# A change to a kernel

A Trainium2 kernel in raw Bass. Each change is traced through the code before it is run; then its result is given, and at the end why.

## The inputs

From the reference program:

~~~python
kernel_name = 'mk_flamingo_gated_d1_seqx_r4_d8d570'
~~~

The reference program's inputs, by name, type and shape:

~~~text
x: float32 [32, 256, 256]
ctx_1024: float32 [32, 77, 256]
mask_BxS2_if0: int32 [32, 77]
g_xattn: float32 [1]
g_ffn: float32 [1]
L0_xattn_W: float32 [256, 256]
L0_xattn_b: float32 [256]
L0_ffn_w_in: float32 [1024, 256]
L0_ffn_w_out: float32 [256, 512]
L0_ffn_w1: float32 [1024, 256]
L0_ffn_w2: float32 [8, 256, 512]
L0_ffn_wg: float32 [2, 256]
L0_ffn_we: float32 [8, 256]
L0_ffn_gb: float32 [2]
L0_ffn_eb: float32 [8]
~~~

## The kernel

This version passes the check below. Parts that the changes do not touch are left out, as marked.

~~~python
from contextlib import ExitStack
import concourse.bass as bass
from concourse import mybir
F = mybir.dt.float32
R = mybir.dt.float32r
BF = mybir.dt.bfloat16
I32 = mybir.dt.int32
ALU = mybir.AluOpType
ACT = mybir.ActivationFunctionType
AX = mybir.AxisListType.X
P = 128
NB, S, D, K = 32, 256, 256, 77
# ... lines 13 to 16 left out
NE = 8
# ... lines 18 to 21 left out
NT = NB * S
NC = 12
NTILE = 76
NG = NTILE // 4
NPAD = 96
NCH = NB // 2
MK0 = 19
DCON = {n: i + 1 for i, n in enumerate(
    "idb ks0 kb0 ones rec pre_zero pre zero_row va_zero va_one wgh0 lb0 tgh brow pbias crow kcol".split())}
GCON = {n: i + 7 for i, n in enumerate("ident caus cauT upb kint fold foldb".split())}
ROUTES = [(4 * c - 4, 8, c) for c in range(1, NCH - 2, 2)] + [(4 * c, 4, c) for c in (NCH - 2, NCH - 1)]
R_EXP1, R_EXP2, R_RANK, R_SCAT = 3, 6, 20, 30
def route_pieces(r):
    return R_SCAT + ROUTES[r][1]
def scatters_before(r):
    return sum(j for _, j, _ in ROUTES[:r])
# ... lines 38 to 54 stand in the diff
                for slot, name, k in stages:
                    slots[slot].append((name, b, k))
        if i % 2 == 1:
            put(i - 4, ((2, "logits", 0), (5, "logitsT", 0)))
# ... lines 59 to 65 stand in the diff
            slots[3].append(("kv", 0, 0))
        if i % 2 == 1 and i + 1 < NB:
            slots[11].append(("kv", i // 2 + 1, 0))
        if i % 2 == 0 and i + 2 < NB:
            slots[8].append(("load_kv", i // 2 + 1, 0))
        for slot in range(12):
# ... lines 72 to 75 left out
            if slot == 3 and i + 2 < NB:
                order.append(("load_x", i + 2, 0))
            while at["ffn"] < (12 * (i - 5) + slot - 9) // 2 * 2:
                order.append(("ffn", at["ffn"] // 24, at["ffn"] % 24))
# ... lines 80 to 96 stand in the diff
        order.append(("ffn", at["ffn"] // 24, at["ffn"] % 24))
        at["ffn"] += 1
        n += 1
        if at["r"] == len(ROUTES) - 1 and at["k"] > R_RANK + 3 or at["r"] == len(ROUTES):
# ... lines 101 to 127 stand in the diff
        def freed(use):
            kind, n, k = use
            return {
# ... lines 131 to 140 left out
        def take(ring, *use):
            first, count, wide = {"P": (0, 2, 2), "S": (4, 2, 1), "F": (6, 2, 1), "B": (0, 8, 1)}[ring]
# ... lines 143 to 148 left out
        def sbs(c):
            def sb(name, shape, dt=F):
                return c.enter_context(nc.sbuf_tensor(name, shape, dt))
            return sb
        sb = sbs(ctx)
# ... lines 154 to 160 stand in the diff
        tg = sb("tg", [P, 3])
        used = {}
        def carve(rows, shape, of=w2a):
# ... lines 164 to 170 left out
            letters = "abcde"[0:len(shape)]
            return v.rearrange("p (" + " ".join(letters) + ") -> p " + " ".join(letters),
# ... lines 173 to 178 stand in the diff
        mhalf = sb("mhalf", [P, 2])
        mkT = sb("mkT", [K, NB], I32)
        pbias = sb("pbias", [K, NB])
# ... lines 182 to 191 stand in the diff
        wgh = sb("wgh", [P, 2, P], R)
        pad = sb("pad", [P, NB, K], BF)
        first = sb("first", [P, 2, K], BF)
        kf = carve(P, [2 * G, K], af)
# ... lines 196 to 206 left out
        mr = sb("mr", [P, 2, 2])
# ... lines 208 to 213 left out
        mT = carve(32, [2, S])
        OT = carve(P, [4, S], af)
        rden = sb("rden", [P, 2, H])
# ... lines 217 to 232 stand in the diff
        io = sb("io", [P, 64])
        gm = sb("gm", [P, 8, 2])
# ... lines 235 to 254 left out
        OHR = sb("OHR", [P, 8, NC])
        rec = sb("rec", [P, 8, 4])
        slot = sb("slot", [P, 8], I32)
        stage = Pt[:, :, :].rearrange("p h s -> p (h s)")
        pre = OHR[:, :, :].rearrange("p a c -> p (a c)")
        mk_s = [v.bitcast(I32).rearrange("p (b k) -> p b k", k=K) for v in (
            af[:, 4736:4736 + MK0 * K], gf[:, :, :].rearrange("p a n -> p (a n)")[:, 0:(NB - MK0) * K])]
        own = x1[96:KR, :, :, :].rearrange("r a t d -> r (a t d)")[:, 0:2 * H * K]
        win_s = stage[:, 0:2048].rearrange("p (c n) -> p c n", c=2)
        wout_s = stage[:, 2048:3072].rearrange("p (c n) -> p c n", c=4)
# ... lines 265 to 282 stand in the diff
        uu2 = sb("uu2", [P, 512])
# ... lines 284 to 306 stand in the diff
            e.dma_start(gx[:, 0:1], A["g_xattn"].partition_broadcast(P)).then_inc(s["cst"], 16)
            e.dma_start(gx[:, 1:2], A["g_ffn"].partition_broadcast(P)).then_inc(s["cst"], 16)
            e.dma_start(wgf[:, :, 0:2], A["wgT"].rearrange("(c p) n -> p c n", p=P)).then_inc(s["cst"], 16)
            e.dma_start(wgf[:, :, 2:10], A["weT"].rearrange("(c p) n -> p c n", p=P)).then_inc(s["cst"], 16)
            e.dma_start(io[:, :], A["io12"].partition_broadcast(P)).then_inc(s["cst"], 16)
            for n in range(2):
                e.dma_start(mk_s[n], A["mask_BxS2_if0"][MK0 * n:(MK0, NB)[n], :].partition_broadcast(P)).then_inc(
                    s["mk"], 16)
            e.dma_start(win_s, A["winT"].rearrange("(c p) n -> p c n", p=P)).then_inc(s["w0"], 16)
            e.dma_start(wout_s, A["woutT"].rearrange("(c p) n -> p c n", p=P)).then_inc(s["w1"], 16)
            e.dma_start(wt_s, A["WT"].rearrange("(c p) n -> p c n", p=P)).then_inc(s["w2"], 16)
# ... lines 318 to 332 stand in the diff
                    at = e.value_load(ti[0:1, k:k + 1], min_val=0, max_val=(NC * NT) // P + NTILE - 1)
                    e.dma_start(rt[:, k, :], tab.rearrange("(k p) c -> k p c", p=P)[bass.ds(at, 1), :, :].rearrange(
                        "o p c -> (o p) c")).then_inc(chunks(c)[0], 16)
            for stage_, b, k in order:
                h = b % 2
                if stage_ == "load_x":
                    if b >= 2:
                        e.wait_ge(s["xn"], b - 1)
                    e.dma_start(xt[:, h, :, :], A["x"][b].rearrange("(t p) d -> p t d", p=P)).then_inc(
# ... lines 342 to 389 left out
                elif stage_ == "ffn" and k in (19, 23):
                    hb = (k - 16) // 4
                    n = 2 * b + hb
                    e.wait_ge(s["res"], n + 1)
                    e.dma_start(y[n * S:(n + 1) * S, D:2 * D].rearrange("(t p) d -> p t d", p=P), res[:, hb, :, :]).then_inc(
                        s[f"yr{hb}"], 16)
                elif stage_ == "weights":
                    e.wait_ge(s["dcon"], DCON["lb0"])
                    e.dma_start(lbias[0:2, :], A["L0_ffn_gb"].rearrange("(n a) -> n a", a=1)).then_inc(s["lb"], 16)
                    e.dma_start(lbias[2:10, :], A["L0_ffn_eb"].rearrange("(n a) -> n a", a=1)).then_inc(s["lb"], 16)
                    e.wait_ge(s["dcon"], DCON["zero_row"])
                    e.dma_start(y[NT:NT + 1, :], res[0:1, 0, :, :].rearrange("p t d -> p (t d)")).then_inc(s["clr"], 16)
                elif stage_ == "clear":
# ... lines 403 to 413 stand in the diff
                    e.wait_ge(s["ti"], 1)
                    e.wait_ge(s["scat"], 16 * (NT // P))
# ... lines 416 to 422 stand in the diff
            for o in range(8):
                e.wait_ge(s[f"o{o}"], 16 * len(range(o, NTILE, 8)))
        def tensor(e):
            for stage_, b, k in order:
                h = b % 2
                g, ks = b % G, (b // G) % 2
                if stage_ == "xT":
                    bk, (sem, v) = take("S", "xT", b, 0)
# ... lines 431 to 444 left out
                    bk, (sem, v) = take("P", "mm", b, k)
# ... lines 446 to 457 left out
                    bk, (sem, v) = take("S", "mT", b, 0)
# ... lines 459 to 472 left out
                    pair, (sem, v) = take("P", "sc", b, k)
# ... lines 474 to 484 left out
                    bk, (sem, v) = take("S", "val", b, k)
# ... lines 486 to 497 left out
                    bk, (sem, v) = take("P", "O", b, 0)
# ... lines 499 to 504 left out
                    bk, (sem, v) = take("S", "aT", b, 0)
# ... lines 506 to 513 left out
                    bk, (sem, v) = take("S", "pj", b, 0)
# ... lines 515 to 527 left out
                    bk, (sem, v) = take("S", "x2T", b, 0)
# ... lines 529 to 537 left out
                    bk, (sem, v) = take("S", "lg", c, 0)
# ... lines 539 to 550 left out
                    bk, (sem, v) = take("S", "lgt", c, 0)
# ... lines 552 to 558 left out
                elif stage_ == "ffn" and k < 16:
                    fc, part = k // 4, k % 4
                    half = part // 2
# ... lines 562 to 575 left out
                elif stage_ == "ffn":
# ... lines 577 to 585 left out
                    for t in range(2):
                        at = hb * S + t * P
# ... lines 588 to 592 left out
                elif stage_ == "route" and k == R_RANK:
                    J = ROUTES[b][1]
# ... lines 595 to 626 left out
                if stage_ == "load_x" and b == 0:
                    ffn_ring = "F"
# ... lines 629 to 635 stand in the diff
                        m = e.transpose(o[:, cc, t * P:(t + 1) * P], yt[c % 3][:, 2 * t2 + t, cc * P:(cc + 1) * P], ident[:, :])
                m.then_inc(s["z"], 1)
            def hidden(c, fc):
# ... lines 639 to 645 stand in the diff
                    n = 0
                    for cc in range(2):
                        for w, x in ((w1h, z2h), (w1h, z2l), (w1l, z2h)):
                            m = e.matmul(bk[:, :], w[:, cc, off:off + P], x[:, c % 2, cc, :], start=n == 0, stop=n == 5)
                            n += 1
                    m.then_inc(s[name], 1)
            def experts(c, t):
# ... lines 653 to 660 stand in the diff
                    e.wait_ge(sem, v)
                    o = bk[:, :].rearrange("p (h d) -> p h d", h=2)
                    for fc in range(4):
                        if t == 0 and n == 0:
                            e.wait_ge(s["gl2"], 4 * c + fc + 1)
# ... lines 666 to 674 left out
            for c in range(-1, NG):
                for k in range(4):
                    if c + 1 < NG:
                        hidden(c + 1, k)
                    if c + 2 < NG and k in (1, 2):
                        trans(c + 2, k - 1)
                    if 0 <= c:
                        experts(c, k)
# ... lines 683 to 688 stand in the diff
                    e.wait_ge(s[f"kf{h}"], 16 * (b // 2 + 1))
                    if b >= 1:
                        e.wait_ge(s[f"kb{1 - h}"], 64 * ((b - 1) // 2 + 1))
                        e.wait_ge(s[f"kd{1 - h}"], 96 * ((b - 1) // 2 + 1))
                    e.activation(khi[:, :, :], kf[:, :, :], ACT.Copy).then_inc(s["khi"], 1)
                elif stage_ == "norm":
                    e.wait_ge(s["nm"], b + 1)
# ... lines 696 to 714 left out
                elif stage_ == "scores":
# ... lines 716 to 721 left out
                    e.activation(Pt[0:K, 4 * k:4 * k + 4, :].rearrange("k (n j) t -> k n (j t)", n=2),
                                 bank_of["sc", b, k][0:K, :, :], ACT.Exp,
                                 bias=pbias[:, b:b + 1], scale=0.25).then_inc(s["P"], 1)
# ... lines 725 to 766 left out
                elif stage_ == "route" and k == R_EXP1:
                    J = ROUTES[b][1]
                    e.wait_ge(s["rdif"], b + 1)
                    e.activation(ng[:, 0:J], ng[:, 0:J], ACT.Exp).then_inc(s["re1"], 1)
                elif stage_ == "route" and k == R_EXP2:
                    J = ROUTES[b][1]
                    e.wait_ge(s["rsub"], b + 1)
                    e.activation(e8[:, 0:2 * J, :], e8[:, 0:2 * J, :], ACT.Exp).then_inc(s["re2"], 1)
                elif stage_ == "weights":
                    e.wait_ge(s["own"], 16)
                    e.wait_ge(s["dcon"], DCON["ks0"])
                    for n in range(2):
                        e.activation(Kst[96:KR, n, :, :, :, :].rearrange("r j q a k -> r (j q a k)"), own, ACT.Copy).then_inc(s["ks1"], 1)
                    e.wait_ge(s["dcon"], DCON["wgh0"])
                    e.activation(wgh[:, :, 0:10], wgf[:, :, :], ACT.Copy).then_inc(s["sh"], 1)
                    e.wait_ge(s["w2"], 16)
                    e.activation(wth[:, :, :], wt_s, ACT.Copy).then_inc(s["sh"], 1)
                    e.wait_ge(s["w0"], 16)
# ... lines 785 to 806 stand in the diff
                    e.wait_ge(s["hb2"], 4 * (c - 1))
                e.activation(z2h[:, c % 2, :, t2 * S:(t2 + 1) * S], bank_of["z", c, t2][:, :].rearrange(
                    "p (c t) -> p c t", c=2), ACT.Copy).then_inc(s["z2h"], 1)
            def hidden(c, fc):
# ... lines 811 to 814 left out
                e.activation(tt2[:, :], bank_of["ha2", c, fc][:, :], ACT.Tanh, scale=0.5).then_inc(s["t2"], 1)
                e.wait_ge(s["f2"], n + 1)
# ... lines 817 to 831 stand in the diff
            def moments(src, n, b):
                for t in range(2):
                    i = e.bn_stats(st[:, n, t, :], src[:, t, :])
# ... lines 835 to 841 left out
            def route(r):
                t0, J, c = ROUTES[r]
# ... lines 844 to 859 left out
                    chain[0] = (s[sem], nonlocal_count[0] if value is None else value)
                def after():
                    e.wait_ge(*chain[0])
                after()
                if r == 0:
                    e.wait_ge(s["clr"], 80)
                step(e.tensor_tensor(gm[:, 0:J, 1], g1, g0, ALU.is_gt))
                yield
                step(e.tensor_tensor(dd[:, 0:J], g1, g0, ALU.subtract))
                yield
                after()
                step(e.scalar_tensor_tensor(ng[:, 0:J], dd[:, 0:J], -1.0, dd[:, 0:J], ALU.mult, ALU.min), "rdif", r + 1)
# ... lines 872 to 951 left out
                    step(e.scalar_tensor_tensor(lh[:, :, n, :], by8(r_), 0.5, by8(e_), op, ALU.mult))
                    yield
# ... lines 954 to 959 stand in the diff
            e.memset(Kst[0:96, :, :, :, :, :].bitcast(F), 0.0).then_inc(s["dcon"], 1)
            e.memset(Kbd[:, :, :, :, :, :].bitcast(F), 0.0).then_inc(s["dcon"], 1)
            e.memset(onesb[:, :], 1.0)
            e.memset(carry[:, 0, :], 0.0).then_inc(s["dcon"], 1)
# ... lines 964 to 969 stand in the diff
            e.wait_ge(s["dcon"], DCON["va_zero"])
            e.memset(Vau[:, :, :, :, 16:17], 1.0).then_inc(s["dcon"], 1)
            e.memset(wgh[:, :, :].bitcast(F), 0.0).then_inc(s["dcon"], 1)
            e.memset(lbias[:, :], 0.0).then_inc(s["dcon"], 1)
            e.wait_ge(s["cst"], 16 * 7)
            e.wait_ge(s["tg"], 1)
            e.tensor_scalar(tg[:, 2:3], tg[:, 1:2], 0.5, None, ALU.mult).then_inc(s["dcon"], 1)
            e.tensor_scalar(brow[:, :], brow[:, :], tg[:, 0:1], None, ALU.mult).then_inc(s["dcon"], 1)
            e.tensor_scalar(pbias[:, :], mkT[:, :], 1.0, NEGB, ALU.is_equal, ALU.mult).then_inc(s["dcon"], 1)
# ... lines 979 to 981 left out
            e.tensor_copy(kcol[:, :], kint[:, :]).then_inc(s["dcon"], 1)
            routing = None
            for stage_, b, k in order:
# ... lines 985 to 1035 left out
                    e.scalar_tensor_tensor(x1[:, b % 5, :, :], bank_of["pj", b, 0][:, :].rearrange("p (t n) -> p t n", t=2),
                                           tg[:, 0:1], x1[:, b % 5, :, :], ALU.mult, ALU.add).then_inc(s["x1"], 1)
# ... lines 1038 to 1058 left out
                elif stage_ == "ffn" and k < 16:
# ... lines 1060 to 1065 left out
                    elif part == 3:
# ... lines 1067 to 1069 left out
                        if n >= 2:
                            e.wait_ge(s["gl"], n - 1)
                        e.tensor_tensor(gf[:, n % 2, :], tt[:, n % 2, :], bank_of["hb", b, fc][:, :], ALU.mult).then_inc(s["f"], 1)
                elif stage_ == "ffn" and k in (19, 23):
                    hb = (k - 16) // 4
                    n = 2 * b + hb
                    e.wait_ge(s["so"], n + 1)
                    e.wait_ge(s["x1"], n + 1)
                    if n == 0:
                        e.wait_ge(s["clr"], 80)
                    if b >= 1:
                        e.wait_ge(s[f"yr{hb}"], 16 * b)
                    e.scalar_tensor_tensor(res[:, hb, :, :], bank_of["so", b, hb][:, :].rearrange("p (t n) -> p t n", t=2),
                                           tg[:, 2:3], x1[:, n % 5, :, :], ALU.mult, ALU.add).then_inc(s["res"], 1)
                elif stage_ == "route":
# ... lines 1085 to 1087 left out
                elif stage_ == "weights":
                    for n, (lo, src, hi) in enumerate(((wgh[:, :, 10:20], wgf[:, :, :], wgh[:, :, 0:10]),
                                                       (wtl[:, :, :], wt_s, wth[:, :, :]), (winl[:, :, :], win_s, winh[:, :, :]),
# ... lines 1091 to 1112 stand in the diff
                    e.wait_ge(s["hb2"], 4 * (c - 1))
                at = slice(t2 * S, (t2 + 1) * S)
                low(z2l[:, c % 2, :, at], ("z", c, t2), z2h[:, c % 2, :, at]).then_inc(s["z2l"], 1)
            def hidden(c, fc):
                n = 4 * c + fc
                e.wait_ge(s["t2"], n + 1)
                if n:
                    e.wait_ge(s["f2"], n)
                e.scalar_tensor_tensor(uu2[:, :], tt2[:, :], 1.0, bank_of["ha2", c, fc][:, :], ALU.add, ALU.mult).then_inc(s["u2"], 1)
                e.wait_ge(s["u2"], n + 1)
                e.wait_ge(s["hb2"], n + 1)
                if n >= 2:
                    e.wait_ge(s["gl2"], n - 1)
                e.tensor_tensor(gf2[:, fc % 2, :], uu2[:, :], bank_of["hb2", c, fc][:, :], ALU.mult).then_inc(s["f2"], 1)
# ... lines 1127 to 1132 stand in the diff
                    e.wait_ge(s[f"ly{c % 3}{t // 2}"], 32 * (c // 3 + 1))
                for n in range(2):
# ... lines 1135 to 1137 left out
                        e.wait_ge(s["acc1"], 2 * k + 1)
                    e.scalar_tensor_tensor(ot[:, o, :], v[:, 0, :], rt[:, k, 1 + n:2 + n],
                                           ot[:, o, :] if n else yt[c % 3][:, t, D:2 * D], ALU.mult, ALU.add).then_inc(s["acc0"], 1)
# ... lines 1141 to 1155 stand in the diff
                        experts(c, k)
        def tiles(e, k):
            if k == 0:
                e.wait_ge(s["T1"], 1)
                e.tensor_scalar(nti[:, 0, :], bank_of["T1", 0, 0][0:NC, 0:P], float(P - 1), None, ALU.add).then_inc(s["nt"], 1)
# ... lines 1161 to 1181 left out
            else:
                o = bank_of["T3", 0, 0]
                e.wait_ge(s["T3"], 1)
                e.wait_ge(s["pj"], NB)
                e.tensor_copy(ti[:, :], o[0:1, 0:NTILE]).then_inc(s["ti"], 1)
                e.tensor_copy(ei[:, :, 0], o[0:1, P:P + NTILE]).then_inc(s["ei"], 1)
                e.tensor_scalar(ei[:, :, 1], o[0:1, 2 * P:2 * P + NTILE], 1.0, None, ALU.add).then_inc(s["ei"], 1)
        def gpsimd(e):
            def gather(c, t):
# ... lines 1191 to 1196 stand in the diff
                    e.wait_ge(s[("xn", "n2")[n]], b)
                e.tensor_scalar(ve[:, n, :], mv[:, n, :, 1], EPS, None, ALU.add).then_inc(s[f"ve{n}"], 1)
                e.wait_ge(s[f"ve{n}"], b + 1)
                e.tensor_tensor(rs[:, n, :], ve[:, n, :], mhalf[:, :], ALU.pow).then_inc(s[f"rs{n}"], 1)
            e.memset(ident[:, :], 0.0).then_inc(s["gcon"], 1)
            e.memset(caus[:, :], 0.0).then_inc(s["gcon"], 1)
            e.memset(cauT[:, :], 0.0).then_inc(s["gcon"], 1)
            e.memset(upb[:, :], 1.0).then_inc(s["gcon"], 1)
# ... lines 1205 to 1207 left out
            e.affine_select(out=ident[:, :], in_=ident[:, :], compare_op=ALU.not_equal, fill=1.0, base=0,
                            pattern=[[-1, P]], channel_multiplier=1).then_inc(s["gcon"], 1)
            e.affine_select(out=caus[:, :], in_=caus[:, :], compare_op=ALU.is_ge, fill=NEG, base=0,
                            pattern=[[-1, K]], channel_multiplier=1).then_inc(s["gcon"], 1)
            e.affine_select(out=cauT[:, :], in_=cauT[:, :], compare_op=ALU.is_ge, fill=NEGP, base=0,
                            pattern=[[1, K]], channel_multiplier=-1).then_inc(s["gcon"], 1)
            e.affine_select(out=upb[:, :], in_=upb[:, :], compare_op=ALU.is_ge, fill=0.0, base=-1,
                            pattern=[[1, P]], channel_multiplier=-1).then_inc(s["gcon"], 1)
            e.iota(kint[:, :], pattern=[[0, 1]], base=0, channel_multiplier=1).then_inc(s["gcon"], 1)
            for n in range(2):
                if n:
                    e.wait_ge(s["gcon"], GCON["fold"])
                e.affine_select(out=fold[:, :], in_=fold[:, :], compare_op=ALU.not_equal, fill=1.0, base=-10 * n,
                                pattern=[[-1, 10]], channel_multiplier=1).then_inc(s["gcon"], 1)
            for stage_, b, k in order:
# ... lines 1223 to 1229 left out
                    e.tensor_copy(Vau[:, h, :, :, 0:16], vf[:, :, :].rearrange("k g (h d) -> k g h d", h=H)).then_inc(s["vau"], 1)
# ... lines 1231 to 1235 left out
                    e.tensor_tensor(mr[:, 0, :], mv[:, 0, :, 0], rs[:, 0, :], ALU.mult).then_inc(s["mr"], 1)
                    e.wait_ge(s["mr"], b + 1)
                    e.tensor_scalar(mr[:, 1, :], mr[:, 0, :], -1.0, None, ALU.mult).then_inc(s["nm"], 1)
# ... lines 1239 to 1244 left out
                    e.tensor_tensor(first[:, h, :], pad[:, b, :], caus[:, :], ALU.add).then_inc(s["first"], 1)
# ... lines 1246 to 1253 left out
                elif stage_ == "ffn":
                    fc, part = k // 4, k % 4
                    if 1 <= fc < 5 and part == 1:
                        n = 4 * b + fc - 1
                        e.wait_ge(s["gh"], n + 1)
                        e.tensor_tensor(gl[:, fc - 1, :], gf[:, n % 2, :], gh[:, fc - 1, :].bitcast(F), ALU.subtract).then_inc(s["gl"], 1)
                elif stage_ == "route":
                    t0, J, _ = ROUTES[b]
                    j = k - R_SCAT
                    if j == 0:
                        if b == 0:
                            e.wait_ge(s["dcon"], DCON["rec"])
                        else:
# ... lines 1267 to 1273 stand in the diff
                            e.wait_ge(s["clr"], 80)
# ... lines 1275 to 1294 stand in the diff
                if c >= 2 and fc == 0:
# ... lines 1296 to 1309 stand in the diff
                        e.indirect_dma_start(out.rearrange("b s d -> (b s) d"),
                                             bass.IndirectOffsetOnAxis(ap=rt[:, k, 0:1].bitcast(I32), axis=0), ot[:, k % 8, :],
                                             None, bounds_check=NT - 1, oob_is_err=False).then_inc(s[f"o{k % 8}"], 16)
                        if c + 3 < NG:
                            if t == 0:
                                e.wait_ge(*chunks(c + 3))
# ... lines 1316 to 1358 left out
~~~

## The check

Each version is built for the chip and then run in the instruction-level simulator with its race detector on. The run must end, and the outputs must be finite and agree with the reference within bounds. A version can fail by a data race, a semaphore race, a deadlock, NaN or inf, wrong values, a read of memory that it has not written, or a refusal by the build. The simulator fills memory that was never written with NaN and refuses most reads of bytes that still belong to an earlier tile.

## Change 1, to the kernel above

~~~diff
--- before.py
+++ after.py
@@ -38,17 +38,18 @@
 def phase_one():
     order = []
     at = {"ffn": 0, "r": 0, "k": 0}
+    held = len(ROUTES) - 2
     logits = set()
     def route():
         r = at["r"]
-        if r < len(ROUTES) and ROUTES[r][2] in logits:
+        if r < len(ROUTES) and ROUTES[r][2] in logits and not (r == held and at["k"] >= R_SCAT):
             order.append(("route", r, at["k"]))
             at["k"] += 1
             if at["k"] == route_pieces(r):
                 at["r"], at["k"] = r + 1, 0
     order += [("load_x", 0, 0), ("load_x", 1, 0), ("load_kv", 0, 0), ("own", 0, 0), ("moments", 0, 0),
               ("masks", 0, 0)]
-    for i in range(NB + 4):
+    for i in range(NB + 3):
         slots = [[] for _ in range(12)]
         def put(b, stages):
             if 0 <= b < NB:
@@ -59,7 +60,8 @@
         put(i - 2, ((1, "scores", 0), (3, "scores", 1), (5, "scores", 2), (5, "values", 0), (7, "scores", 3), (8, "values", 1),
                     (11, "load_x1", 0), (11, "att", 0)))
         put(i - 1, ((0, "max", 0), (2, "max", 1), (4, "max", 2), (6, "max", 3), (9, "maxT", 0)))
-        put(i - 3, ((2, "bias", 0), (1, "attT", 0), (4, "proj", 0), (7, "norm2", 0), (10, "x2T", 0)))
+        put(i - 3, ((2, "bias", 0), (1, "attT", 0), (4, "proj", 0), (7, "norm2", 0), (10, "x2T", 0)) if i < NB + 2 else
+            ((1, "bias", 0), (1, "attT", 0), (3, "proj", 0), (5, "norm2", 0), (7, "x2T", 0), (9, "logits", 0), (10, "logitsT", 0)))
         put(i, ((2, "norm", 0), (7, "xT", 0), (10, "queries", 0)))
         put(i + 1, ((8, "moments", 0),))
         if i == 0:
@@ -80,17 +82,18 @@
                 at["ffn"] += 1
                 for _ in range(1 if i < NB - 1 else 3):
                     route()
-            x = 12 * (i - NB - 2) + slot - 6
-            if 0 <= x < 2 * NE:
-                order.append(("split_w2", x, 0))
+            if i == NB + 2 and slot == 4:
+                held = None
+            if i == NB + 2 and 5 <= slot < 9:
+                order.append(("split", slot - 5, 0))
         if i == NB + 1:
-            order.append(("load_w2", 0, 0))
+            order.append(("load_w", 0, 0))
         if i == 0:
             order.append(("weights", 0, 0))
         if 1 <= i < 5:
             order.append(("clear", i - 1, 0))
     order.append(("phase_two", 0, 0))
-    n, k = 0, 0
+    n, w, k = 0, 4, 0
     while at["ffn"] < 24 * NCH:
         for _ in range(3):
             route()
@@ -101,27 +104,31 @@
             if n % 2 == 0 and k < 3:
                 order.append(("tiles", 0, k))
                 k += 1
+            elif k == 3 and w < 14:
+                order.append(("split", w, 0))
+                w += 1
     while at["r"] < len(ROUTES):
         route()
     order += [("tiles", 0, x) for x in range(k, 3)]
     order.append(("gather", 0, 0))
     order.append(("records", 0, 0))
-    return order
+    return order, list(range(w, 2 * NE + 4))
 def build(nc, A, out):
     ctx = ExitStack()
     with ctx:
-        order = phase_one()
+        order, left = phase_one()
         names = (
             "xT mm mTp sc val O aT pj x2T lg lgt ha hb so rank T1 T2 T3 z ha2 hb2 ex "
             "tg khi xn xTh mT P ks1 OT aTh x2h lgT t gh re1 re2 sh wh z2h t2 gh2 "
             "dcon klo mom0 mom1 xTl pad mx mhi mlo rden att aTl x1 n2 x2l LG u f res sl rv rdif rsub rcc roh rslot rrec "
             "nt en tk ti ei wl z2l u2 f2 acc0 acc1 "
-            "gcon vau first xb ve0 ve1 rs0 rs1 mr nm gl tok w2p gl2 "
+            "gcon vau first xb ve0 ve1 rs0 rs1 mr nm gl tok ix gl2 "
             "cst lb w0 w1 w2 own mk kf0 kf1 vf0 vf1 kd0 kd1 kb0 kb1 xi0 xi1 xr0 xr1 xr2 xr3 xr4 xs0 xs1 "
-            "mt0 mt1 yn0 yn1 yr0 yr1 clr scat rc0 rc1 rc2 rc3 rc4 wb0 wb1 wb2 wb3 wb4 wb5 "
+            "zz00 zz01 zz10 zz11 mt0 mt1 yn0 yn1 yr0 yr1 clr scat rc0 rc1 rc2 rc3 rc4 wb0 wb1 wb2 wb3 wb4 wb5 "
             "ly00 ly01 ly10 ly11 ly20 ly21 o0 o1 o2 o3 o4 o5 o6 o7")
         s = {n: ctx.enter_context(nc.semaphore("s_" + n)) for n in names.split()}
         y = nc.dram_tensor("y_dram", (NT + 1, 2 * D), F, kind="Internal").ap()
+        y2 = y.rearrange("n (k d) -> (n k) d", k=2)
         tab = nc.dram_tensor("tab_dram", (NC * NT + NPAD * P, 4), F, kind="Internal").ap()
         ps = ctx.enter_context(nc.psum_tensor("ps", [P, 8, 512], F))
         bank_of, user, turn = {}, [None] * 8, {"P": 0, "S": 0, "F": 0, "B": 0}
@@ -154,7 +161,6 @@
         ident = sb("ident", [P, P])
         w2a = sb("w2a", [P, NE * 4 * 2 * D], R)
         Pt = sb("Pt", [P, H, S])
-        af = sb("af", [P, 6272])
         onesb = sb("onesb", [P, P], BF)
         carry = sb("carry", [P, 2, NC], BF)
         gx = sb("gx", [P, 2])
@@ -173,6 +179,7 @@
                                **{letters[i]: shape[i] for i in range(len(shape))})
         ph1 = ExitStack()
         sb = sbs(ph1)
+        af = sb("af", [P, 6272])
         identb = sb("identb", [P, P], BF)
         caus = sb("caus", [P, K], BF)
         cauT = sb("cauT", [K, K], BF)
@@ -182,10 +189,6 @@
         brow = carve(P, [D], af)
         lbias = sb("lbias", [20, 1])
         fold = sb("fold", [20, 10])
-        winh = sb("winh", [P, 2, 1024], R)
-        winl = sb("winl", [P, 2, 1024], R)
-        woh = sb("woh", [P, 4, D], R)
-        wol = sb("wol", [P, 4, D], R)
         wth = sb("wth", [P, 2, D], R)
         wtl = sb("wtl", [P, 2, D], R)
         wgf = sb("wgf", [P, 2, 10])
@@ -217,16 +220,20 @@
         att = carve(P, [2, H, DH], af)
         aTh = carve(P, [2, S])
         aTl = carve(P, [2, S])
+        xn2 = sb("xn2", [P, 2, D])
+        lgT = sb("lgT", [20, 512])
+        res = sb("res", [P, 2, 2, D])
         x1 = sb("x1", [P, 5, 2, D])
-        xn2 = sb("xn2", [P, 2, D])
+        winh = sb("winh", [P, 2, 1024], R)
+        winl = sb("winl", [P, 2, 1024], R)
+        woh = sb("woh", [P, 4, D], R)
+        wol = sb("wol", [P, 4, D], R)
         x2h = sb("x2h", [P, 2, 2, 512], R)
         x2l = sb("x2l", [P, 2, 2, 512], R)
         tt = sb("tt", [P, 2, 512])
         gf = sb("gf", [P, 2, 512])
         gh = sb("gh", [P, 4, 512], R)
         gl = sb("gl", [P, 4, 512], R)
-        res = sb("res", [P, 2, 2, D])
-        lgT = sb("lgT", [20, 512])
         LGg = sb("LGg", [P, 16, 2])
         LGe = sb("LGe", [P, 16, 8])
         upb = sb("upb", [P, P], BF)
@@ -265,18 +272,19 @@
         wt_s = stage[:, 3072:3584].rearrange("p (c n) -> p c n", c=2)
         att_f = att[:, :, :, :].rearrange("p t h d -> p t (h d)")
         w2v = w2a[:, :].rearrange("p (e f h d) -> p e f h d", e=NE, f=4, h=2)
-        yt = [af[:, 2048 * k:2048 * k + 2048].rearrange("p (t d) -> p t d", t=4) for k in range(2)]
         rt = stage[:, 3680:3680 + 4 * NTILE].rearrange("p (k c) -> p k c", c=4)
         ints = stage[0:1, 3984:4096].bitcast(I32)
         ti = ints[:, 0:NTILE]
-        ei = af[0:1, 5920:5920 + 2 * NTILE].bitcast(I32).rearrange("p (t k) -> p t k", k=2)
+        ei = stage[0:1, 3072:3072 + 2 * NTILE].bitcast(I32).rearrange("p (t k) -> p t k", k=2)
+        ix = stage[:, 3232:3240].bitcast(I32)
         tri, thr, cwt, io12, dif = io[:, 0:16], io[:, 16:20], io[:, 20:28], io[:, 28:40], io[:, 40:64]
         ph1.close()
         ph2 = ExitStack()
         sb = sbs(ph2)
         w1h = sb("w1h", [P, 2, 1024], R)
         w1l = sb("w1l", [P, 2, 1024], R)
-        yt.append(sb("yt", [P, 4, 512]))
+        yt = [sb(f"yt{k}", [P, 4, 512]) for k in range(3)]
+        ot = sb("ot", [P, 8, D])
         z2h = sb("z2h", [P, 2, 2, 512], R)
         z2l = sb("z2l", [P, 2, 2, 512], R)
         tt2 = sb("tt2", [P, 512])
@@ -284,23 +292,22 @@
         gf2 = sb("gf2", [P, 2, 512])
         gh2 = sb("gh2", [P, 2, 4, 512], R)
         gl2 = sb("gl2", [P, 2, 4, 512], R)
-        ot = sb("ot", [P, 8, D])
         ph2.close()
         def chunks(c):
             k = min(c, 2) + (c > 5) + (c > 11)
             return s[f"rc{k}"], 16 * 4 * (1, 1, 4, 6, 7)[k]
+        def w1_stage(x):
+            return stage[:, 512 * x:512 * x + 512].rearrange("p (c k n) -> p c k n", c=2, k=2)
         def w2_stage(x):
             h = 512 * (x % 6)
             return stage[:, h:h + 512].rearrange("p (f d) -> p f d", f=2)
-        def w1_stage(fc):
-            h = 512 * ((2 * NE + fc) % 6)
-            return stage[:, h:h + 512].rearrange("p (c k n) -> p c k n", c=2, k=2)
         def w1_part(w, fc):
             return w[:, :, :].rearrange("p c (k n) -> p c k n", k=2)[:, :, :, fc * P:(fc + 1) * P]
+        def w2_part(x, half):
+            n = x - 4
+            return w2v[:, n // 2, 2 * (n % 2):2 * (n % 2) + 2, half, :]
         def w_landed(x):
-            return s[f"wb{x % 6}"], 16 * (x // 6 + 1) + (16 if x >= 2 * NE else 0)
-        def w2_split(x):
-            return (s["w2p"], x // 4 + 1) if x % 4 == 3 else (s["wl"], x - x // 4 + 1)
+            return s[f"wb{x % 6}"], 16 * (x // 6 + 1) + (16 if x % 6 < 4 else 0)
         def sync(e):
             e.dma_start(mkT[:, :], A["maskT"]).then_inc(s["cst"], 16)
             e.dma_start(brow[:, :], A["L0_xattn_b"].partition_broadcast(P)).then_inc(s["cst"], 16)
@@ -318,15 +325,15 @@
             def load_w(x):
                 if x >= 6:
                     e.wait_ge(s["wh"], x - 5)
-                    e.wait_ge(*w2_split(x - 6))
-                if x < 2 * NE:
-                    src = A["w2T"][x // 2].rearrange("(f p) d -> p f d", p=P)
-                    e.dma_start(w2_stage(x), src[:, 2 * (x % 2):2 * (x % 2) + 2, :]).then_inc(s[f"wb{x % 6}"], 16)
+                    e.wait_ge(s["wl"], x - 5)
+                if x >= 4:
+                    n = x - 4
+                    src = A["w2T"][n // 2].rearrange("(f p) d -> p f d", p=P)
+                    e.dma_start(w2_stage(x), src[:, 2 * (n % 2):2 * (n % 2) + 2, :]).then_inc(s[f"wb{x % 6}"], 16)
                 else:
-                    f = (x - 2 * NE) * P
                     src = A["w1T"].rearrange("(c p) (k n) -> p c k n", p=P, k=2)
                     for c in range(2):
-                        e.dma_start(w1_stage(x - 2 * NE)[:, c], src[:, c, :, f:f + P]).then_inc(s[f"wb{x % 6}"], 16)
+                        e.dma_start(w1_stage(x)[:, c], src[:, c, :, x * P:(x + 1) * P]).then_inc(s[f"wb{x % 6}"], 16)
             def records(c):
                 for t in range(4):
                     k = 4 * c + t
@@ -403,11 +410,11 @@
                     e.wait_ge(s["dcon"], DCON["pre"])
                     e.dma_start(tab.rearrange("(p k r) c -> p k (r c)", p=P, r=24)[:, 9 * b:9 * b + 9, :],
                                 pre.unsqueeze(1).broadcast_to([P, 9, 96])).then_inc(s["clr"], 16)
-                elif stage_ == "load_w2":
+                elif stage_ == "load_w":
                     e.wait_ge(s["val"], 2 * NB)
                     for x in range(6):
                         load_w(x)
-                elif stage_ == "split_w2":
+                elif stage_ == "split":
                     if b + 6 < 2 * NE + 4:
                         load_w(b + 6)
                 elif stage_ == "tiles" and k == 2:
@@ -416,7 +423,11 @@
                     records(0)
                     records(1)
                 elif stage_ == "records":
-                    for c in range(2, NG):
+                    records(2)
+                    for x in left:
+                        if x + 6 < 2 * NE + 4:
+                            load_w(x + 6)
+                    for c in range(3, NG):
                         records(c)
             for n in ("yn0", "yn1", "yr0", "yr1"):
                 e.wait_ge(s[n], 16 * (NB // 2))
@@ -629,7 +640,10 @@
             def trans(c, t2):
                 bk, (sem, v) = take("B", "z", c, t2)
                 e.wait_ge(sem, v)
-                e.wait_ge(s[f"ly{c % 3}{t2}"], 32 * (c // 3 + 1))
+                if c < 2:
+                    e.wait_ge(s[f"zz{c}{t2}"], 32)
+                else:
+                    e.wait_ge(s[f"ly{c % 3}{t2}"], 32 * (c // 3 + 1))
                 o = bk[:, :].rearrange("p (c t) -> p c t", c=2)
                 for t in range(2):
                     for cc in range(2):
@@ -639,7 +653,7 @@
                 if fc == 0:
                     e.wait_ge(s["z2l"], 2 * c + 2)
                 if c == 0:
-                    e.wait_ge(s["wl"], 3 * NE // 2 + fc + 1)
+                    e.wait_ge(s["wl"], fc + 1)
                 for name, off in (("ha2", fc * P), ("hb2", 512 + fc * P)):
                     bk, (sem, v) = take("B", name, c, fc)
                     e.wait_ge(sem, v)
@@ -653,8 +667,7 @@
                 k = 4 * c + t
                 if k == 0:
                     e.wait_ge(s["ei"], 2)
-                    e.wait_ge(*w2_split(2 * NE - 2))
-                    e.wait_ge(*w2_split(2 * NE - 1))
+                    e.wait_ge(s["wl"], 2 * NE + 4)
                 for n in range(2):
                     val = e.value_load(ei[0:1, k, n:n + 1], min_val=0, max_val=NE - 1)
                     bk, (sem, v) = take("B", "ex", k, n)
@@ -683,6 +696,12 @@
         def scalar(e):
             e.wait_ge(s["cst"], 16 * 7)
             e.activation(tg[:, 0:2], gx[:, :], ACT.Tanh).then_inc(s["tg"], 1)
+            def split(x):
+                e.wait_ge(*w_landed(x))
+                if x < 4:
+                    e.activation(w1_part(w1h, x), w1_stage(x), ACT.Copy).then_inc(s["wh"], 1)
+                else:
+                    e.activation(w2_part(x, 0), w2_stage(x), ACT.Copy).then_inc(s["wh"], 1)
             for stage_, b, k in order:
                 h = b % 2
                 if stage_ == "kv":
@@ -785,22 +804,10 @@
                     e.activation(winh[:, :, :], win_s, ACT.Copy).then_inc(s["sh"], 1)
                     e.wait_ge(s["w1"], 16)
                     e.activation(woh[:, :, :], wout_s, ACT.Copy).then_inc(s["sh"], 1)
-                elif stage_ == "split_w2":
-                    fs = slice(2 * (b % 2), 2 * (b % 2) + 2)
+                elif stage_ == "split":
                     if b == 0:
                         e.wait_ge(s["pj"], NB)
-                    e.wait_ge(*w_landed(b))
-                    e.activation(w2v[:, b // 2, fs, 0, :], w2_stage(b), ACT.Copy).then_inc(s["wh"], 1)
-            e.wait_ge(s["res"], NB)
-            e.wait_ge(s["gl"], 4 * NCH)
-            e.wait_ge(s["yr0"], 16 * NCH)
-            e.wait_ge(s["yr1"], 16 * NCH)
-            e.wait_ge(s["yn0"], 16 * NCH)
-            e.wait_ge(s["yn1"], 16 * NCH)
-            e.wait_ge(s["scat"], 16 * (NT // P))
-            def w1(fc):
-                e.wait_ge(*w_landed(2 * NE + fc))
-                e.activation(w1_part(w1h, fc), w1_stage(fc), ACT.Copy).then_inc(s["wh"], 1)
+                    split(b)
             def trans(c, t2):
                 e.wait_ge(s["z"], 2 * c + t2 + 1)
                 if c >= 2 and t2 == 0:
@@ -817,15 +824,15 @@
                 if c >= 2:
                     e.wait_ge(s["ex"], 8 * (c - 1))
                 e.activation(gh2[:, c % 2, fc, :], gf2[:, fc % 2, :], ACT.Copy).then_inc(s["gh2"], 1)
-            w1(0)
             trans(0, 0)
             trans(0, 1)
-            for fc in range(1, 4):
-                w1(fc)
             for c in range(-1, NG):
                 for k in range(4):
                     if c + 1 < NG:
                         hidden(c + 1, k)
+                    if c == -1:
+                        for x in left[3 * k:3 * k + 3] if k < 3 else left[9:]:
+                            split(x)
                     if c + 2 < NG and k in (1, 2):
                         trans(c + 2, k - 1)
         def vector(e):
@@ -954,6 +961,13 @@
                 after()
                 step(e.tensor_reduce(rec[:, 0:J, 1:3], lh, AX, ALU.add), "rrec", r + 1)
                 yield
+            def split(x):
+                e.wait_ge(s["wh"], x + 1)
+                if x < 4:
+                    i = e.tensor_tensor(w1_part(w1l, x), w1_stage(x), w1_part(w1h, x).bitcast(F), ALU.subtract)
+                else:
+                    i = e.tensor_tensor(w2_part(x, 1), w2_stage(x), w2_part(x, 0).bitcast(F), ALU.subtract)
+                i.then_inc(s["wl"], 1)
             nonlocal_count = [0]
             e.wait_ge(s["gcon"], GCON["ident"])
             e.tensor_copy(identb[:, :], ident[:, :]).then_inc(s["dcon"], 1)
@@ -964,6 +978,7 @@
             e.memset(rec[:, :, :], 0.0).then_inc(s["dcon"], 1)
             e.memset(pre, 0.0).then_inc(s["dcon"], 1)
             e.wait_ge(s["dcon"], DCON["pre_zero"])
+            e.memset(pre.rearrange("p (n c) -> p n c", c=4)[:, :, 3:4].bitcast(I32), 2 * NT)
             e.memset(pre.rearrange("p (n c) -> p n c", c=4)[:, :, 0:1].bitcast(I32), NT).then_inc(s["dcon"], 1)
             e.memset(res[0:1, 0, :, :], 0.0).then_inc(s["dcon"], 1)
             e.memset(Vau[:, :, :, :, :], 0.0).then_inc(s["dcon"], 1)
@@ -1091,22 +1106,10 @@
                                                        (wol[:, :, :], wout_s, woh[:, :, :]))):
                         e.wait_ge(s["sh"], n + 1)
                         e.tensor_tensor(lo, src, hi.bitcast(F), ALU.subtract).then_inc(s["sl"], 1)
-                elif stage_ == "split_w2" and b % 4 != 3:
-                    fs = slice(2 * (b % 2), 2 * (b % 2) + 2)
-                    e.wait_ge(s["wh"], b + 1)
-                    e.tensor_tensor(w2v[:, b // 2, fs, 1, :], w2_stage(b), w2v[:, b // 2, fs, 0, :].bitcast(F),
-                                    ALU.subtract).then_inc(s["wl"], 1)
+                elif stage_ == "split":
+                    split(b)
                 elif stage_ == "tiles":
                     tiles(e, k)
-            e.wait_ge(s["gl"], 4 * NCH)
-            e.wait_ge(s["yr0"], 16 * NCH)
-            e.wait_ge(s["yr1"], 16 * NCH)
-            e.wait_ge(s["yn0"], 16 * NCH)
-            e.wait_ge(s["yn1"], 16 * NCH)
-            e.wait_ge(s["scat"], 16 * (NT // P))
-            def w1(fc):
-                e.wait_ge(s["wh"], 2 * NE + fc + 1)
-                e.tensor_tensor(w1_part(w1l, fc), w1_stage(fc), w1_part(w1h, fc).bitcast(F), ALU.subtract).then_inc(s["wl"], 1)
             def trans(c, t2):
                 e.wait_ge(s["z2h"], 2 * c + t2 + 1)
                 if c >= 2 and t2 == 0:
@@ -1127,6 +1130,9 @@
             def experts(c, t):
                 k = 4 * c + t
                 o = k % 8
+                if k == 0:
+                    e.wait_ge(s["yr0"], 16 * NCH)
+                    e.wait_ge(s["yr1"], 16 * NCH)
                 if k >= 8:
                     e.wait_ge(s[f"o{o}"], 16 * (k // 8))
                 if t % 2 == 0:
@@ -1141,15 +1147,15 @@
                     e.wait_ge(s["acc0"], 2 * k + n + 1)
                     e.scalar_tensor_tensor(ot[:, o, :], v[:, 1, :], rt[:, k, 1 + n:2 + n], ot[:, o, :],
                                            ALU.mult, ALU.add).then_inc(s["acc1"], 1)
-            w1(0)
             trans(0, 0)
             trans(0, 1)
-            for fc in range(1, 4):
-                w1(fc)
             for c in range(-1, NG):
                 for k in range(4):
                     if c + 1 < NG:
                         hidden(c + 1, k)
+                    if c == -1:
+                        for x in left[3 * k:3 * k + 3] if k < 3 else left[9:]:
+                            split(x)
                     if c + 2 < NG and k in (1, 2):
                         trans(c + 2, k - 1)
                     if 0 <= c:
@@ -1191,6 +1197,17 @@
                 e.indirect_dma_start(yt[c % 3][:, t, :], None, y,
                                      bass.IndirectOffsetOnAxis(ap=rt[:, 4 * c + t, 0:1].bitcast(I32), axis=0),
                                      bounds_check=NT, oob_is_err=True).then_inc(s[f"ly{c % 3}{t // 2}"], 16)
+            def gather_z(c, t):
+                e.indirect_dma_start(yt[c][:, t, 0:D], None, y2,
+                                     bass.IndirectOffsetOnAxis(ap=rt[:, 4 * c + t, 3:4].bitcast(I32), axis=0),
+                                     bounds_check=2 * NT + 1, oob_is_err=True).then_inc(s[f"zz{c}{t // 2}"], 16)
+            def gather_res(c, t):
+                k = 4 * c + t
+                if k == 0:
+                    e.wait_ge(s["yr0"], 16 * NCH)
+                    e.wait_ge(s["yr1"], 16 * NCH)
+                e.indirect_dma_start(yt[c][:, t, D:2 * D], None, y2, bass.IndirectOffsetOnAxis(ap=ix[:, k:k + 1], axis=0),
+                                     bounds_check=2 * NT + 1, oob_is_err=True).then_inc(s[f"ly{c}{t // 2}"], 16)
             def root(n, b):
                 e.wait_ge(s[f"mom{n}"], 2 * b + 2)
                 if b >= 1:
@@ -1267,7 +1284,9 @@
                             e.wait_ge(s["scat"], 16 * scatters_before(b))
                         e.iota(rec[:, 0:J, 0:1].bitcast(I32), pattern=[[P, J], [0, 1]], base=t0 * P,
                                channel_multiplier=1).then_inc(s["tok"], 1)
-                        e.wait_ge(s["tok"], b + 1)
+                        e.iota(rec[:, 0:J, 3:4].bitcast(I32), pattern=[[2 * P, J], [0, 1]], base=2 * t0 * P,
+                               channel_multiplier=2).then_inc(s["tok"], 1)
+                        e.wait_ge(s["tok"], 2 * b + 2)
                         e.wait_ge(s["rslot"], b + 1)
                         e.wait_ge(s["rrec"], b + 1)
                         if b == 0:
@@ -1275,20 +1294,16 @@
                     if j >= 0:
                         e.indirect_dma_start(tab, bass.IndirectOffsetOnAxis(ap=slot[:, j:j + 1], axis=0), rec[:, j, :], None,
                                              bounds_check=NC * NT - 1, oob_is_err=False).then_inc(s["scat"], 16)
-                elif stage_ == "split_w2" and b % 4 == 3:
-                    e.wait_ge(s["wh"], b + 1)
-                    e.tensor_tensor(w2v[:, b // 2, 2:4, 1, :], w2_stage(b), w2v[:, b // 2, 2:4, 0, :].bitcast(F),
-                                    ALU.subtract).then_inc(s["w2p"], 1)
                 elif stage_ == "gather":
                     e.wait_ge(s["pj"], NB)
                     e.wait_ge(s["yn0"], 16 * NCH)
                     e.wait_ge(s["yn1"], 16 * NCH)
-                    e.wait_ge(s["yr0"], 16 * NCH)
-                    e.wait_ge(s["yr1"], 16 * NCH)
                     for c in range(2):
                         e.wait_ge(*chunks(c))
                         for t in range(4):
-                            gather(c, t)
+                            gather_z(c, t)
+                        e.tensor_scalar(ix[:, 4 * c:4 * c + 4], rt[:, 4 * c:4 * c + 4, 3].bitcast(I32), 1, None,
+                                        ALU.add).then_inc(s["ix"], 1)
             def hidden(c, fc):
                 n = 4 * c + fc
                 e.wait_ge(s["gh2"], n + 1)
@@ -1296,14 +1311,19 @@
                     e.wait_ge(s["ex"], 8 * (c - 1))
                 e.tensor_tensor(gl2[:, c % 2, fc, :], gf2[:, fc % 2, :], gh2[:, c % 2, fc, :].bitcast(F),
                                 ALU.subtract).then_inc(s["gl2"], 1)
-            e.wait_ge(s["res"], NB)
-            e.wait_ge(*chunks(2))
-            for t in range(4):
-                gather(2, t)
             for c in range(-1, NG):
                 for t in range(4):
                     if c + 1 < NG:
                         hidden(c + 1, t)
+                    if c < 1:
+                        if t == 0:
+                            e.wait_ge(s["ix"], c + 2)
+                        gather_res(c + 1, t)
+                    if c == -1:
+                        if t == 0:
+                            e.wait_ge(s["res"], NB)
+                            e.wait_ge(*chunks(2))
+                        gather(2, t)
                     if 0 <= c:
                         k = 4 * c + t
                         e.wait_ge(s["acc1"], 2 * k + 2)
~~~

### Trace

1. The diff, in its order.
 - `phase_one`: `held` pauses route 13 or so at `R_SCAT`. The outer loop is one trip shorter, and the last trip carries bias, attT, proj, norm2, x2T and both logits stages.
 - Stages `load_w` and `split` now cover 20 pieces, with w1 as 0..3 and w2 as 4..19. `left` is returned.
 - Semaphores: `w2p` goes; `ix` and `zz00..zz11` come.
 - `y2` is a half-row view of `y`.
 - `af` moves from the permanent buffers to the head of `ph1`. `xn2, lgT, res, x1` move ahead of `winh`. `yt` is all in `ph2`, and `ot` follows it. `ei` moves to `stage`, and `ix` is new there.
 - `w_landed`, `load_w`, PE's waits on `wl`, and the scalar and vector `split`s change. The long wait lists before phase two go.
 - Record column 3 carries `2*token`; gathers of chunks 0 and 1 are split into `gather_z` and `gather_res`.

2. Landing counts. `w_landed(0)` is 32 (two DMAs). `w_landed(4)` is 16, `w_landed(6)` is 48 = 32+16, `w_landed(10)` is 32, and `w_landed(18)` is 80 = 32+48. All match. `load_w(6)` waits `wh`>=1 and `wl`>=1, so slot 0 is free and its older increments are finished.

3. Does the split sequence deadlock? FFN entries reach (348+11-9)//2*2 = 350 of 384, leaving 34 trips. The last route drains at three pieces a trip, then come three tiles on even trips, then splits 4..13. About 19 trips remain for ten splits, so `left` is 14..19, and sync issued loads 14..19 at splits 8..13. Scalar and vector do 14..16 at k=0 and 17..19 at k=1. PE expert 0 waits `wl`>=20. It closes.

4. Stage addresses. Weight slots use floats 0..3071, `ei` 3072..3223, `ix` 3232..3239, `rt` 3680..3983, `ti` 3984..4059: disjoint. The `ei` and `ix` writes follow `pj`>=NB.

5. Record column 3. `pre` gets 2*NT in column 3 after `pre_zero`, before the counted memset on the same queue. Each route issues two iotas, and `tok`>=2b+2 is exact. The iota gives 2*(t0*P + P*j + p). `y2` row 2n is the z half and 2n+1 the residual half; the bound is 2*NT+1. The GpSimd +1 stays near 16385, exact in fp32.

6. Gather counts. `zz{c}{t//2}` receives two increments of 16, and PE waits 32. `gather_res` gives `ly00..ly11` 32, which the vector expert waits for; chunk 3 then waits 64. `ix`>=1 and >=2 precede their users. `gather(2,t)` follows `yr0`, `yr1` and `res`. These agree.

7. Phase-two overlay, from the start of `ph1`: `w1h` 0..8191, `w1l` 8192..16383, `yt` 16384..40959, `ot` 40960..49151, `z2h` 49152..57343. `af` is 0..25087. So `w1h` and `w1l` now lie on `af[0:4096]`, whereas before the change `af` was a permanent buffer that weights never covered.

8. Do the long-lived `res` and `x1` collide? Vector reads `x1[31 % 5 = 1]` after `so`; scalar writes `z2h` after `z`, without a `res` wait. Visible tensors up to `first` take about 36.5 KB, so `x1` starts at about 44.7 KB or later. Slot 1 would then end near 48.8 KB, under `ot`, if little else is allocated. Lines 196 to 206 and 208 to 213 are left out, so its address stays open. `ot` itself is guarded by `yr0` and `yr1` at k=0.

9. Who still reads `af` when `split(0)` writes? `brow = carve(P, [D], af)` is the first printed carve in `af`, ahead of `kf`. If carving runs upward from 0, which lines 164 to 170 would show, it is floats 0..255. `w1_part(w1h, 0)` writes floats 0..127 and 512..639 of each row block, meeting `brow[0:128]`.

10. The reader of `brow` is the `bias` stage. Its body is left out. The semaphore row of GpSimd counters, "gcon vau first xb ve0 ... gl2", holds `xb`, which fits a GpSimd addition of `brow` into `x1`. The vector stage then adds `pj*tg` to that `x1`.

11. What orders that read before the write? Scalar at `split` b=0 prints `e.wait_ge(s["pj"], NB)` and then `w_landed(0)`. `pj` counts PE projections, which need the transposed attention (`aTh` by scalar, `aTl` by vector), the weights and a bank. None of these names `xb` for b=31. The earlier slot for bias (1, ahead of attT and proj) is a place in the emitted list. Across engines it gives no order, since by the Trainium skill's architecture page engines meet only through semaphores.

12. Could an indirect chain close it? Vector's x1(31) at slot 3 presumably waits `xb`. Scalar would inherit that through a vector increment issued with or after x1(31) and awaited before slot 5's split. FFN entries there are 340..343, that is chunk 14, k=4..7. Vector's `f` for fc=1 is k=7, and a scalar copy of it would come at a later k. The tanh inputs come from PE. The scalar and vector bodies of these parts are left out, so a link through `u` or a bank release cannot be excluded. `load_w` waits only on `val`, which precedes bias.

13. Among the other `af` users, `att` and `OT` feed attT, hence `pj`; `kf` is consumed before scores. These close by `pj`. `yt1` covers `identb`, `fold` and `wgh`, all consumed before the records exist.

14. Weighing. Counts, indices and liveness hold. The open places are the scalar `w1h` write over `brow` against the last bias read, and `x1` under `z2h`. Both would be unordered accesses, reported as data races; the first is met earlier. Each rests partly on lines left out. The forecast leans modestly to a data race over a pass.

Verdict before the run: it fails with a data race (chance of passing: 46 in 100).

### Result

The version failed with a data race.

~~~text
RaceCondition: Single-core race (core 0)
WRITE(w1h) without proper synchronization with prior op READ(af) which is Pool instruction #414, but this WRITE is only synchronized with Pool instructions through #413.
Prior Instruction I-23032 :  PL TensorTensor wait:S[s_xr1]>=112 out=[dt.float32@x1_set+512:[[2560, 128], [1, 512]]] in=[dt.float32@x1_set+512:[[2560, 128], [1, 512]], dt.float32@af_set:[[6272, 128], [0, 2], [1, 256]]] op=AluOpType.add  update:S[s_xb]++1
Current Instruction I-17282 : ACT Activation wait:S[s_wb0]>=32 out=[dt.float32r@w1h_set:[[2048, 128], [512, 4], [1, 128]]] in=[dt.float32@Pt_set:[[4096, 128], [1, 512]], 0, 1, 0] func=ActivationFunctionType.Copy  update:S[s_wh]++1
~~~

## Trying a fix

Steps 9 to 11 found it: Pool #414 reads `af` and updates `s_xb`, while the ACT write of `w1h` is synchronized only through #413. Its `s_xr1>=112` marks b=31. Scalar needs `xb` at `NB` before its first split; vector's `w1l` write follows through `wh`.

~~~diff
--- before.py
+++ after.py
@@ -808,4 +808,5 @@
                     if b == 0:
                         e.wait_ge(s["pj"], NB)
+                        e.wait_ge(s["xb"], NB)
                     split(b)
             def trans(c, t2):
~~~

The wait puts every `w1h` write after the last `brow` read, provided `xb` rises once per batch, which the message's whole-tile add makes likely. Bias 31 stands before split 0 in every queue, so no cycle is apparent. The remaining risk is a second overlay race, since the positions of `x1`, `res` and the routing buffers rest partly on left-out lines. A pass is likelier. Chance of passing: 77 in 100.

The patched version failed with a data race.

~~~text
RaceCondition: Single-core race (core 0)
WRITE(z2h) without proper synchronization with prior op READ(x1) which is DVE instruction #1276, but this WRITE is only synchronized with DVE instructions through #1274.
Prior Instruction I-20609 : DVE TensorScalarPtr wait:S[s_yr1]>=240 out=[dt.float32@res_set+512:[[1024, 128], [1, 512]]] in=[dt.float32@ps_set:[[4096, 128], [1, 512]], dt.float32@tg_set+2:[[3, 128], [1, 1]], dt.float32@x1_set+512:[[2560, 128], [1, 512]]] op0=AluOpType.mult reverse0=False op1=AluOpType.add reverse1=False apply_transpose=False is_tensor_scalar_addr=False is_scalar_tensor_tensor=True is_tensor_tensor_scan=False negate_second_output=False  update:S[s_res]++1
[cut]
~~~

### A second try, on top of the first

The first race is gone, so its cause and wait were right; another that it hid now shows. Before the message's cut, the ACT write of `z2h` meets DVE #1276, which reads `x1` at +512 and updates `s_res`, with DVE ordered only through #1274. `s_yr1>=240` is `16 * b` for b=15, hb=1, thus n=31, slot 1. Step 8 named this pair. The change moved `x1` ahead of `winh`, under `z2h`, and removed scalar's `e.wait_ge(s["res"], NB)`. Scalar's `trans(0, 0)` waits only for `z`, whose gather of the first halves needs `yn0` and `yn1`, not the last residual. Scalar must see `res` at `NB` before that first copy; vector's `z2l` write follows it. A wait in `gather_z` would also delay the gathers, so scalar is the place.

~~~diff
--- before.py
+++ after.py
@@ -826,4 +826,5 @@
                     e.wait_ge(s["ex"], 8 * (c - 1))
                 e.activation(gh2[:, c % 2, fc, :], gf2[:, fc % 2, :], ACT.Copy).then_inc(s["gh2"], 1)
+            e.wait_ge(s["res"], NB)
             trans(0, 0)
             trans(0, 1)
~~~

`res` rises once for each n, so `NB` follows the last `x1` read, and vector issues it before its own phase two; no cycle arises. The main risk is `res` itself. Its last store ends with `yr1`, which scalar does not await. If left-out buffers push `res` past 49152 bytes, `z2h` races that store. Its place just ahead of `x1`, and the `yr` guard set for `ot`, suggest that it ends below, so a pass is favoured. Chance of passing: 72 in 100.

The patched version passed the check.

The pass bears out both waits together, and the guess that `xb` rises once per batch, which rested on left-out lines. It was not run on a chip. Both waits cure real unordered overwrites. The second gives up the overlap of scalar's first `z` copies with the last residuals. That `res` ends below 49152 bytes stays a guess at left-out lines: no race on it was reported, but its address was not shown.

## Why change 1 failed

The rule that decides both faults: when one engine overwrites bytes that another engine still reads, the write needs a semaphore chain from the last read. It comes from the messages and from the Trainium skill's architecture page, where engines synchronise only through semaphores.

For `brow`, the protection before the change was its place: `af` was a permanent buffer, which `w1h` did not overlap. The projection does not need the bias add, so the wait on `pj` could not stand in for it.

For `x1`, scalar had `e.wait_ge(s["res"], NB)` before phase two. With it gone, the first `z` copies needed only the stored first halves of `y`, and the last residual is a separate product. A wait on one half says nothing of a reader that serves the other.

A chip has the same unordered overwrites. The first could add weight values in place of bias, the second transposed `z` values in place of `x1`. How often is not run.

The trace in hindsight. The forecast was right. Steps 9 to 11 decided the first fault; the message confirms the `brow` offset and the `xb` increment, which rested on left-out lines, and ends step 12's doubt about an indirect chain.

Step 8 raised the second fault and left it open. The second message settles it: slot 1 of `x1` overlaps `z2h`, so by step 7's addresses `x1` starts above 45056 and below 55296 bytes. Slot 1 therefore does not end under `ot`, near 48.8 KB, as the step allowed if little else is allocated.

Step 1, "pauses route 13 or so", is false: `ROUTES` has 7+2=9 entries, so `held` is 7. Step 3, "The last route drains at three pieces a trip, then come three tiles", is false: tiles start once `at["k"]` passes 23, before the 34 pieces end. Its "About 19 trips remain" is too low as well: even if the last route had not begun, tiles would fall on trips 8, 10 and 12, and 22 of the 34 trips would remain for the ten splits.

To carry over. When a buffer moves from permanent space into a region that a later phase reuses, or when a phase's opening waits are removed, list every engine's last read of the bytes and check that each overlaying write is ordered after that read, by a semaphore chain where the reader is another engine; a side input such as a bias may not be covered by the wait on the main product.
